# A change to a kernel

A Trainium2 kernel in raw Bass. Each change is traced through the code before it is run; then its result is given, and at the end why.

## The inputs

From the reference program:

~~~python
kernel_name = 'mk_gnn_preln_d1_gnn_r32_bc9a25'
~~~

The reference program's inputs, by name, type and shape:

~~~text
x: float32 [3125, 64]
src: int32 [53125]
dst: int32 [53125]
edge_attr_64: float32 [53125, 64]
L0_gnn_u: float32 [1, 16]
L0_gnn_W1a: float32 [128, 128]
L0_gnn_b1a: float32 [128]
L0_gnn_W1b: float32 [64, 128]
L0_gnn_b1b: float32 [64]
L0_gnn_W2a: float32 [128, 128]
L0_gnn_b2a: float32 [128]
L0_gnn_W2b: float32 [64, 128]
L0_gnn_b2b: float32 [64]
L0_gnn_Wr: float32 [64, 128]
L0_gnn_br: float32 [64]
~~~

## The kernel

This version passes the check below. Parts that the changes do not touch are left out, as marked.

~~~python
import math
from contextlib import ExitStack
import concourse.bass as bass
# ... lines 4 to 10 stand in the diff
        for fill in (128,) * 16 if kind == "O" else (TILE_A, TILE_B) * 8:
            lanes += [e + p if p < fill and e + p < E else -1 for p in range(128)]
            e += fill
    assert e >= E
    return lanes
def gnn_layer(nc, x_chunks, x, src_cols, dst, dst_blocks, dst_cols, edges_T, edges_rows, w_early, w_late, out):
    f32, i32, bf16, f32r = mybir.dt.float32, mybir.dt.int32, mybir.dt.bfloat16, mybir.dt.float32r
    ALU, ACT, AX = mybir.AluOpType, mybir.ActivationFunctionType, mybir.AxisListType
    N, D = x.shape
    HID = 128
    EP = edges_T.shape[1]
    GE, BE, K = 1024, 512, 8
    NG, NBK, NP = EP // GE, EP // BE, EP // GE // 2
# ... lines 24 to 30 stand in the diff
    UNIT, UNITS = TILE_A + TILE_B, K // 2
    assert (UNIT + NB) // 2 <= 128
# ... lines 33 to 39 stand in the diff
    KT = [K] * NG
    for v in (0, 1):
        KT[NG - 2 + v] = min(K, max(0, -(-(E_REAL - EDGE0[NP - 1] - v * GE) // 128)))
    LG = NG if KT[NG - 1] else NG - 1
    O_GROUPS = [g for g in range(LG) if ORDER[g // 2] == "O"]
    assert O_PAIRS[-1] == NP - 1 and KT[NG - 2] > 0
    PARTS = [UNITS if g in C_GROUPS else -(-KT[g] * 2 // K) for g in range(LG)]
# ... lines 47 to 53 stand in the diff
    assert window(0, 0) >= -PAD_L and max(window(i, blocks_of(i) - 1) for i in range(NP)) + 2 * WS <= N + PAD_R
    MAGIC = 1.5 * 2 ** 23
    EPS = 1e-5
    PAIRS = [5, 5, 2, 2, 2]
    PAIRED = [5, 5, 2]
    NPH, NCP = len(PAIRS), len(PAIRED)
# ... lines 60 to 69 left out
    C = [math.ceil((expected(ph) + 3.8 * math.sqrt(expected(ph))) / 128) for ph in range(NPH)]
# ... lines 71 to 73 left out
    BEGIN = [sum(C[:ph]) * NB * 128 for ph in range(NPH)]
    SLOTS = sum(C) * NB * 128
    SPILL = 2 * GE * max(PAIRS)
    RW, SW = HID + 16, HID + 2
    MARK, ONE, DEST = HID, HID + 1, HID + 2
    HW = DEST + 1
    CR = 3
    CU = UNITS * len(C_GROUPS)
    c_mean = [2 * UNITS * pairs * (UNIT / NB / 2 + 0.25) for pairs in PAIRED]
# ... lines 83 to 89 stand in the diff
    C_SLOTS = C_BEGIN[-1] + NB * C_CAP[-1] + CU * 128
    assert C_SLOTS < 2 ** 15
    XR, PR = 2, 2
    MIDDLE = 127.5
    SCALE = 256
# ... lines 95 to 100 left out
    ACT_FROM = 6
    EB, DB, WB, PB = 3, 4, 2, 4
    TPR = 12
    BUSY = 20
    RR = 4
# ... lines 106 to 116 left out
    def matmuls(v):
        kind, ph, b0, m = v
# ... lines 119 to 122 left out
    rounds = []
    after = [[] for _ in range(NG)]
    queues = [[v for v in sum_rounds if v[1] != NPH - 1], node_rounds]
    def ready(v, g):
        kind, ph = v[:2]
        return kind != "sum" or g >= END_GROUP[ph] + AFTER_PHASE[ph]
# ... lines 129 to 141 stand in the diff
        for queue in queues:
            while queue and ready(queue[0], g) and room >= matmuls(queue[0]):
                room -= matmuls(queue[0])
                after[g].append(len(rounds))
# ... lines 146 to 157 left out
    last_perm = [halves[1] for halves in perm_rounds]
    def last_touch(r):
        kind, ph, b0, m = rounds[r]
        return max([q for q in range(r) if rounds[q][0] == "sum" and rounds[q][2] < b0 + m and b0 < rounds[q][2] + rounds[q][3]],
                   default=None)
    with ExitStack() as ctx:
        def sb(name, shape, dt=f32):
            return ctx.enter_context(nc.sbuf_tensor(name, shape, dt))
# ... lines 166 to 196 left out
        stat = sb("stat", [BN, 4, NB])
        hT_all = sb("hT", [D + 1, PAD_L + N + PAD_R])
        hT = hT_all[:, PAD_L:PAD_L + N]
        xr = sb("xr", [BN, NB, D])
# ... lines 201 to 208 stand in the diff
        flag = sb("flag", [1, 1], i32)
        src_in = sb("src_in", [128, NG, K], i32)
        srcq = sb("srcq", [128, NG, K])
        mark = sb("mark", [128, NG, K])
# ... lines 213 to 220 left out
        dstb = sb("dstb", [128, DB // 2, GE], i32)
        eo = sb("eo", [128, EB, GE])
        pw = sb("pw", [128, WB, KW, HID])
        pay = sb("pay", [128, PB, K, RW])
# ... lines 225 to 231 stand in the diff
        x_lo = sb("x_lo", [TILE_A, XR, K, 128], f32r)
        perm = sb("perm", [TILE_A, PR, 4, 256], f32r)
        moved = sb("moved", [128, 2, 512])
        pwx = sb("pwx", [128, 2, KW, HW])
        near_c = sb("near_c", [128, NP, KW])
        place_one = sb("place_one", [128, 1])
# ... lines 238 to 244 stand in the diff
        picked = slot_t[:].rearrange("p k b -> p (k b)")[:, 0:NB * PK].rearrange("p (b k) -> p b k", b=NB)
        wx = sb("wx", [128, 2, PK])
        slot_x = sb("slot_x", [128, 2, PK])
        dest_x = sb("dest_x", [128, 2, PK])
# ... lines 249 to 278 left out
        dst_all = sb("dst_all", [128, NG * K], i32)
        bank = ctx.enter_context(nc.psum_tensor("bank", [128, 8, 512], f32))
        RANK_ALL = bank[:, 6, 0:(PK + 1) * NQ].rearrange("p (k b) -> p k b", b=NQ)
        RANK = RANK_ALL[:, 0:PK, :]
# ... lines 283 to 289 stand in the diff
            wm="weights_combined", we="combined_evacuated",
            oh="onehot_made", H="hidden_part_made", ev="hidden_part_relu", pos="slots_ready",
            rc="row_counts", rk="ranks_made", rkd="ranks_moved_on", rkf="ranks_checked",
            bc="windows_checked", bt="check_transposed", ct="counts_transposed", bd="least_count",
# ... lines 294 to 297 left out
        names.update(oha="onehot_made_by_scalar", ml="lanes_negated", sqo="distances_squared")
        S = {k: sem(v) for k, v in names.items()}
# ... lines 300 to 304 left out
        s_xe = [sem(f"paired_edges_loaded_{u}") for u in range(XR)]
        s_src, s_chk, s_dx = sem("src_loaded"), sem("check_loaded"), sem("dst_cols_loaded")
# ... lines 307 to 317 left out
        def region(ph, b, m):
            if ph >= NPH:
                p = ph - NPH
                first = C_BEGIN[p] + b * C_CAP[p]
                return pairs_dram[first:first + m * C_CAP[p], :].rearrange("(v p t) w -> p v (t w)", p=128, t=CT[p])
            first = BEGIN[ph] + b * C[ph] * 128
            return slots_dram[first:first + m * C[ph] * 128, :].rearrange("(v p t) w -> p v (t w)", p=128, t=C[ph])
        def round_tiles(r):
            kind, ph, b0, m = rounds[r]
# ... lines 327 to 332 left out
        def made(g):
            return PART0[g] + PARTS[g]
# ... lines 335 to 345 left out
        def ones_in(c):
            return 64 * (c % 2)
# ... lines 348 to 356 left out
        def _(sp):
# ... lines 358 to 389 left out
            def clear_chunks(p, piece):
# ... lines 391 to 393 left out
                sp.dma_start(per[b0:b1, C_LEAST[p]:, :].rearrange("b (p t) w -> p b (t w)", t=2),
                             zeros[0:n, :].unsqueeze(1).to_broadcast((n, b1 - b0, 4 * RW))).then_inc(s_cfill[p], 16)
# ... lines 396 to 403 left out
            sp.dma_start(hT[D:D + 1, ONES_EARLY:N].rearrange("o (a p) -> o a p", p=BN),
                         ones_row[:, 0:BN].unsqueeze(1).to_broadcast((1, (N - ONES_EARLY) // BN, BN))).then_inc(s_ones, 16)
# ... lines 406 to 409 left out
            load_edges(3)
            sp.wait_ge(S["zero"], 1)
            clear(0, 0)
# ... lines 413 to 419 stand in the diff
            clear(0, 3)
            load_edges(5)
            def load_round(r):
                kind, ph, b0, m = rounds[r]
# ... lines 424 to 472 left out
            for upto, parts in zip(OUT_AT, OUT_PARTS):
                hi = tails[upto - 1][1] + tails[upto - 1][2]
# ... lines 475 to 490 left out
        def _(pool):
            G = nc.gpsimd
            def count(t, pattern, first, down):
                return G.iota(t, pattern=pattern, base=first, channel_multiplier=down, allow_small_or_imprecise_dtypes=True)
# ... lines 495 to 500 left out
            pool.wait_ge(S["id"], 1)
            G.affine_select(out=ident[:], in_=ident[:], compare_op=ALU.not_equal, fill=1.0, base=0,
                            pattern=[[-1, 128]], channel_multiplier=1).then_inc(S["id"], 1)
            pool.wait_ge(S["id"], 2)
# ... lines 505 to 507 left out
            count(bucket_row[:], [[1, NQ]], 0, 0).then_inc(S["const"], 1)
            G.memset(all_rows[:], 1.0).then_inc(S["const"], 1)
# ... lines 510 to 512 left out
            G.memset(base[:, :, NB:NQ], float(SLOTS + SPILL)).then_inc(S["id"], 1)
            pool.wait_ge(S["id"], 3)
            G.affine_select(out=below[:], in_=below[:], compare_op=ALU.is_gt, fill=0.0, base=0,
                            pattern=[[1, 128]], channel_multiplier=-1).then_inc(S["const"], 1)
            for n in range(1, len(RUNS) - 1):
                last = lanes_from(n)
# ... lines 519 to 525 stand in the diff
            last.then_inc(S["late"], 1)
            pool.wait_ge(S["pad"], 1)
            for g in range(LG):
                if g in C_GROUPS:
                    c = C_GROUPS.index(g)
# ... lines 531 to 537 stand in the diff
                    continue
                n = O_GROUPS.index(g)
                u = n % PB
                if n == 2 * PAIRS_BEFORE_CLEAR:
                    pool.wait_ge(s_fill[0], 16 * len(CLEAR_PIECES))
                if n and n % 2 == 0 and n // 2 in STARTS:
                    pool.wait_ge(s_fill[STARTS.index(n // 2)], 16 * len(CLEAR_PIECES))
                pool.wait_ge(S["pos"], n + 1)
                pool.wait_ge(S["ev"], 1 if g == 0 else made(g))
                for k in range(KT[g]):
                    if g == 0 and k == K // 2:
                        pool.wait_ge(S["ev"], 2)
# ... lines 550 to 564 left out
        def _(dve):
            V = nc.vector
            done = [0]
            def link(ins):
                done[0] += 1
                ins.then_inc(S["v"], 1)
                dve.wait_ge(S["v"], done[0])
# ... lines 572 to 607 left out
            def ranks_a(j):
# ... lines 609 to 617 left out
                V.tensor_tensor(fours, twos_two[:, :, 0, :], twos_two[:, :, 1, :], ALU.add).then_inc(S["rc"], 1)
            def ranks_b(j):
                i = O_PAIRS[j]
                dve.wait_ge(S["rk"], j + 1)
# ... lines 622 to 628 stand in the diff
                    if n >= PB:
                        dve.wait_ge(s_sc[u], scatters_of(u, n))
                    V.tensor_copy(pay[:, u, :, MARK], mark[:, 2 * i + v, :])
                    V.tensor_copy(pos_i[:, u, :], pos[:, v * K:(v + 1) * K]).then_inc(S["pos"], 1)
# ... lines 633 to 642 left out
            def split_row(parts, row, unit, ready):
                link(V.tensor_scalar(parts[:], row, MAGIC * unit, -MAGIC * unit, ALU.add, ALU.add))
                V.tensor_tensor(parts[32:33, :], row[32:33, :], parts[32:33, :], ALU.subtract).then_inc(ready, 1)
            def late_lanes():
                dve.wait_ge(S["lane"], 2)
                link(V.tensor_scalar(lane[:, RUNS[1]:NP, :], lane[:, RUNS[1]:NP, :], 1.0 / PER_NODE, MAGIC, ALU.mult, ALU.add))
                link(V.tensor_scalar(lane[:, RUNS[1]:NP, :], lane[:, RUNS[1]:NP, :], -MAGIC, place[:], ALU.add, ALU.add))
                V.memset(one[:], 1.0)
                link(V.tensor_scalar(place_one[:], place[:], 1.0, None, ALU.add))
                V.tensor_scalar(near_c[:], lane[:], place_one[:], None, ALU.subtract)
# ... lines 653 to 659 stand in the diff
                V.tensor_scalar(slots_near, slot_no, -MIDDLE, None, ALU.add)
                V.memset(x_lo[:].bitcast(f32), 0.0)
                link(V.memset(pwx[:], 0.0))
                for s in range(2):
# ... lines 664 to 667 left out
                V.scalar_tensor_tensor(pwx[:, 1, :, ONE], place[:].to_broadcast((128, KW)), WS + SEEN - 0.5, pwx[:, 1, :, ONE], ALU.is_lt, ALU.mult
                                       ).then_inc(S["xw"], 1)
# ... lines 670 to 674 left out
            def chunk_steps(q):
# ... lines 676 to 681 left out
                link(V.scalar_tensor_tensor(steps_b, units, unit_p[0:UB, q:q + 1], steps_b, ALU.is_gt, ALU.mult))
                link(V.tensor_tensor(steps[:, q], steps_a, steps_b, ALU.add))
            def chunk_rows(r):
                kind, n, _, _ = rounds[r]
# ... lines 686 to 703 stand in the diff
                                dst_x[0:TILE_A, pair, lanes].unsqueeze(2).to_broadcast((TILE_A, K, SEEN)), ALU.is_equal)
                V.tensor_tensor(lo[:, :, edges_in(c)], staged[:, c % XR], hi[:, :, edges_in(c)].bitcast(f32), ALU.subtract).then_inc(S["xp"], 1)
            def unit_onehots(r):
                kind, c, half, _ = rounds[r]
# ... lines 708 to 713 left out
                V.tensor_tensor(perm[:, n % PR], slots_near[0:TILE_A].unsqueeze(1).to_broadcast((TILE_A, 4, 256)),
                                slot_x[0:TILE_A, c // 2 % 2, k:k + 4].unsqueeze(2).to_broadcast((TILE_A, 4, 256)), ALU.is_equal).then_inc(S["ohp"], 1)
            def take_row_counts(r):
                dve.wait_ge(S["ag"], r + 1)
                V.tensor_scalar(rows_m[:], bank[0:UNITS * NB, 4 + r % 2, 0:2], 0.5 + 2.0 ** -10, MAGIC, ALU.mult, ALU.add).then_inc(S["tk"], 1)
                dve.wait_ge(S["tk"], taken_by[r])
                V.tensor_scalar(rows_b[:], rows_m[:].unsqueeze(2).to_broadcast((UNITS * NB, 2, 128)), -MAGIC, None, ALU.add).then_inc(S["rb"], 1)
            def take_chunk_ranks(r):
                kind, n, _, _ = rounds[r]
                W = bank[:, 4 + r % 2, 0:NB * (PK + 1)].rearrange("p (b t) -> p b t", t=PK + 1)
                dve.wait_ge(S["ag"], r + 1)
                link(V.tensor_copy(c_carry[:], W[0:33, :, PK]))
                V.scalar_tensor_tensor(picked[:], W[:, :, 0:PK], -MIDDLE, eq_c[:], ALU.add, ALU.mult).then_inc(S["tk"], 1)
                dve.wait_ge(S["tk"], taken_by[r])
# ... lines 728 to 735 stand in the diff
                p = C_STARTS.index(n + 1) - 1
# ... lines 737 to 749 stand in the diff
                    dve.wait_ge(S["H"], made(O_GROUPS[n - EB]))
                for a in range(KW):
                    p = node_half(n)
                    V.tensor_scalar(eo[p, n % EB, a * HB:(a + 1) * HB], dstb[p, n % DB // 2, a * HB:(a + 1) * HB],
                                    lane[p, O_GROUPS[n] // 2, a:a + 1], None, ALU.is_equal).then_inc(S["oh"], 1)
            def hots(r):
                kind, ph, b0, m = rounds[r]
# ... lines 757 to 768 left out
            def summed(r):
                kind, ph, b0, m = rounds[r]
                return bank[0:BN, 4 + r % 2, 0:m * SW].rearrange("p (v w) -> p v w", w=SW)
            taken = set()
            def take(r):
                kind, ph, b0, m = rounds[r]
                if r in taken:
                    return
                taken.add(r)
                if kind == "perm":
                    return
                if kind == "ccount":
                    return take_row_counts(r)
                if kind == "crank":
                    return take_chunk_ranks(r)
                dve.wait_ge(S["ag"], r + 1)
                if kind == "sum":
                    if last_touch(r) is None:
                        dve.wait_ge(S["sz"], 1)
                    else:
                        dve.wait_ge(S["tk"], taken_by[last_touch(r)])
                    V.tensor_tensor(sums[:, b0:b0 + m, :], sums[:, b0:b0 + m, :], summed(r), ALU.add).then_inc(S["tk"], 1)
                elif kind == "h":
                    dve.wait_ge(s_xr, 16 * len(HALVES))
                    V.tensor_tensor(xr[:, b0:b0 + m, :], xr[:, b0:b0 + m, :], bank[0:BN, 4 + r % 2, 0:m * D].rearrange("p (b f) -> p b f", f=D),
                                    ALU.add).then_inc(S["tk"], 1)
# ... lines 795 to 829 stand in the diff
                link(V.tensor_reduce(bad[:, 3 + 2 * ph:4 + 2 * ph], region_fill[:, 0:NB], axis=AX.X, op=ALU.min))
                link(V.tensor_scalar(bad[:, 2 + 2 * ph:3 + 2 * ph], bad[:, 2 + 2 * ph:3 + 2 * ph], C[ph] * 128 + 0.5, None, ALU.is_gt))
                V.tensor_scalar(bad[:, 3 + 2 * ph:4 + 2 * ph], bad[:, 3 + 2 * ph:4 + 2 * ph], LEAST[ph] - 0.5, None, ALU.is_lt
                                ).then_inc(S["rkf"], 1)
# ... lines 834 to 838 left out
            def check_chunks(p):
# ... lines 840 to 844 left out
                link(V.tensor_scalar(bad[:, least:least + 1], bad[:, least:least + 1], SCALE * (C_LEAST[p] - 0.5), None, ALU.is_lt))
            def check_windows():
                dve.wait_ge(s_chk, 16)
                V.memset(beside_by[:, 0:1], float(1 - SEEN))
# ... lines 849 to 856 stand in the diff
            onehot(0)
            for i in range(NP):
                j = O_PAIRS.index(i) if i in O_PAIRS else None
                if i == 0:
                    link(V.tensor_scalar(mark[:], srci[:], 1.0, None, ALU.add))
                    V.memset(zeros[:, 2 * RW:], 0.0).then_inc(S["zero"], 1)
# ... lines 863 to 870 left out
                if i == 1:
# ... lines 872 to 874 left out
                    V.memset(sums[:], 0.0).then_inc(S["sz"], 1)
                    dve.wait_ge(S["const"], 4)
# ... lines 877 to 883 left out
                    chunk_steps(1)
                rounds_after(2 * i)
                if j is not None and j + 1 < len(O_PAIRS):
                    ranks_a(j + 1)
# ... lines 888 to 894 stand in the diff
                    take(r - 1)
            hots(NT0)
            take(NT0 - 1)
            dve.wait_ge(S["tk"], taken_by[NT0 - 1])
            link(V.tensor_reduce(bad[:, FIRST_BAD + 1:FIRST_BAD + 2], bad[:, 2:FIRST_BAD + 1], axis=AX.X, op=ALU.max))
            V.tensor_reduce(stat[:, 0, 0:1], sums[:, :, MARK], axis=AX.X, op=ALU.min).then_inc(S["bc"], 1)
            def take_tail(q):
# ... lines 902 to 905 left out
                V.tensor_tensor(tot[:, q % 2, 0:m, :], sums[:, b0:b0 + m, :], summed(r), ALU.add).then_inc(S["tk"], 1)
# ... lines 907 to 943 left out
            with dve.If(is_bad > 0):
# ... lines 945 to 950 left out
                for half in range(2):
# ... lines 952 to 957 left out
                    for b in range(NB):
                        last = V.tensor_copy(sums[:, b, half * 64:half * 64 + 65], slow_acc(b))
# ... lines 960 to 962 left out
                def step(ins):
# ... lines 964 to 981 left out
        def _(act):
            A = nc.scalar
            act.wait_ge(S["ones"], 1)
            A.activation(warm[:], place[0:1, :], ACT.Sqrt)
            def squares(part):
                b0, b1 = X_PARTS[part]
                act.wait_ge(S["xc"], part + 1)
                A.activation(ot[:, b0:b1, :], xc[:, b0:b1, :], ACT.Square).then_inc(S["sq"], 1)
                act.wait_ge(S["sq"], part + 1)
                A.activation(xc[:, b0:b1, :], xc[:, b0:b1, :], ACT.Relu).then_inc(S["rx"], 1)
            def deviation(part):
                b0, b1 = X_PARTS[part]
                act.wait_ge(S["var"], part + 1)
                A.activation(stat[:, 2, b0:b1], stat[:, 1, b0:b1], ACT.Sqrt).then_inc(S["sd"], 1)
            def evacuate_hT(part):
                for a in range(parts_after[part - 1] if part else 0, parts_after[part]):
                    b0, n = hT_parts[a]
                    act.wait_ge(S["hTt"], a + 1)
                    A.copy(hT[0:D, b0 * BN:(b0 + n) * BN], bank[0:D, 4 + a % 2, 0:n * BN]).then_inc(S["hTe"], 1)
            def copy_window(g):
                act.wait_ge(S["pw"], g // 2 + 1)
                if g in C_GROUPS:
                    c = C_GROUPS.index(g)
                    if c == 0:
                        act.wait_ge(S["xw"], 1)
# ... lines 1007 to 1013 stand in the diff
                    act.wait_ge(S["H"], made(O_GROUPS[n - WB]))
                p, blocks = node_half(n), blocks_of(g // 2)
                A.copy(pw[p, n % WB, 0:blocks, :], bank[p, 7, 0:blocks * HID].rearrange("p (k h) -> p k h", h=HID)).then_inc(S["pc"], 1)
            def relu(g):
# ... lines 1018 to 1021 left out
                for half in range(PARTS[g]):
# ... lines 1023 to 1025 left out
                    A.activation(pay[:, u, k0:k1, 0:HID], bank[:, part % HIDDEN_BANKS, 0:(k1 - k0) * HID].rearrange("p (k h) -> p k h", h=HID),
                                 ACT.Relu).then_inc(S["ev"], 1)
            def onehot(n):
                g = O_GROUPS[n]
                act.wait_ge(s_dst[n % DB], 16 * (n // DB + 1))
                act.wait_ge(S["H"], made(O_GROUPS[n - EB]))
                if n == ACT_FROM:
                    act.wait_ge(S["ml"], 1)
                    act.wait_ge(S["oh"], KW * ACT_FROM)
                p = node_half(n)
                for half in range(PARTS[g]):
                    for a in range(half * KW // 2, (half + 1) * KW // 2):
                        last = A.activation(eo[p, n % EB, a * HB:(a + 1) * HB], dstb[p, n % DB // 2, a * HB:(a + 1) * HB], ACT.Square,
                                            bias=minus_lane[p, g // 2, a:a + 1])
                    last.then_inc(S["sqo"], 1)
                    act.wait_ge(S["sqo"], 2 * (n - ACT_FROM) + half + 1)
                    e = eo[p, n % EB, half * GE // 2:(half + 1) * GE // 2]
                    A.activation(e, e, ACT.Relu, scale=-1.0, bias=one[p, :]).then_inc(S["oha"], 1)
            def round_features(c):
# ... lines 1045 to 1050 stand in the diff
                if n >= 2:
                    kind, c, half, _ = rounds[unit_round[n - 2]]
                    act.wait_ge(S["H"], PART0[C_GROUPS[c]] + 2 * half + 2)
                act.wait_ge(S["ag"], r + 1)
                A.copy(moved[:, n % 2, :], bank[:, 4 + r % 2, :]).then_inc(S["ep"], 1)
            def relu_unit(c, u):
                part = PART0[C_GROUPS[c]] + u
# ... lines 1058 to 1065 stand in the diff
                A.copy(w2r[:], bank[:, 4, 128:128 + D])
                A.activation(z_bias[:], bank[:, 4, 192:193], ACT.Identity, bias=b2a)
                A.activation(v_row[:], bank[0:1, 4, 320:320 + HID], ACT.Identity, scale=-1.0)
                A.copy(wl[D:D + 1, 576:576 + D], bank[D:D + 1, 4, 256:256 + D]).then_inc(S["we"], 1)
# ... lines 1070 to 1079 left out
            evacuate_hT(1)
            copy_window(2)
            copy_window(3)
            relu(2)
# ... lines 1084 to 1101 stand in the diff
                if g == 6:
                    late_weights()
                if g in O_GROUPS and g + 1 in C_GROUPS:
                    round_features(C_GROUPS.index(g + 1))
                if g + EB in O_GROUPS and O_GROUPS.index(g + EB) >= ACT_FROM:
                    onehot(O_GROUPS.index(g + EB))
            def mean(q):
# ... lines 1109 to 1112 left out
                for v in range(m):
                    last = A.activation(sbar[:, q % 2, v, :], tot[:, q % 2, v, 0:HID], ACT.Copy, scale=cnt[:, q % 2, v, 1:2])
                last.then_inc(S["sb"], 1)
# ... lines 1116 to 1152 left out
        def _(pe):
            T = nc.tensor
            I = ident
            pe.wait_ge(S["id"], 2)
            def transpose_h(part):
                pe.wait_ge(S["h"], part + 1)
                for a in range(parts_after[part - 1] if part else 0, parts_after[part]):
# ... lines 1160 to 1162 left out
                    for v in range(n):
                        last = T.transpose(bank[0:D, 4 + a % 2, v * BN:(v + 1) * BN], h[:, b0 + v, :], I[0:BN, 0:BN])
                    last.then_inc(S["hTt"], 1)
            def project_windows(i):
# ... lines 1167 to 1175 left out
                for c in range(blocks_of(i)):
                    n0 = PAD_L + window(i, c)
                    last = T.matmul(bank[:, 7, c * HID:(c + 1) * HID], hT_all[:, n0:n0 + 2 * WS], we_in[0:D + 1, :], start=True, stop=True,
# ... lines 1179 to 1197 left out
            def ranks_before(j):
# ... lines 1199 to 1204 left out
                for f in range(PK // 4):
                    last = count_on(RANK_ALL[:, 4 * f + 4:PK + 1, :], all_rows[:], fours[:, f:f + 1, :].to_broadcast((128, PK - 4 * f - 3, NQ)))
                last.then_inc(S["rk"], 1)
            def hidden(g):
# ... lines 1209 to 1213 left out
                pe.wait_ge(S["pc"], g + 1)
                for k in range(KT[g]):
                    a, part = k * KW // K, PART0[g] + k * 2 // K
                    if k % (K // 2) == 0 and part >= HIDDEN_BANKS:
                        pe.wait_ge(S["ev"], part - HIDDEN_BANKS + 1)
                    if k % (K // KW) == 0:
# ... lines 1220 to 1226 stand in the diff
                        last.then_inc(S["H"], 1)
            def paired_hidden(c, half):
                g = C_GROUPS[c]
                if c < 2 and half == 0:
                    pe.wait_ge(s_wx[c], 16)
                if half == 0:
                    pe.wait_ge(S["pc"], g + 1)
                n = perm_no[perm_rounds[c][half]]
                pe.wait_ge(S["ep"], n + 1)
                for u in (2 * half, 2 * half + 1):
                    part = PART0[g] + u
# ... lines 1238 to 1244 stand in the diff
                kind, ph, b0, m = rounds[r]
                if r == 0:
                    pe.wait_ge(S["we"], 1)
                if r >= 2 and rounds[r - 2][0] == "perm":
                    pe.wait_ge(S["ep"], copied_by[r - 2])
# ... lines 1250 to 1252 left out
                if kind == "sum":
                    pe.wait_ge(S["oh2"], sum_no[r] + 1)
                    for v in range(m):
                        for t in range(TB[ph]):
                            n = v * TB[ph] + t
                            last = T.matmul(o[0:BN, v * SW:(v + 1) * SW], oh2[:, r % 2, n, :], rows[:, sum_no[r] % RR, n, 0:SW],
                                            start=(t == 0), stop=(t == TB[ph] - 1), skip_group_check=True)
                elif kind == "perm":
# ... lines 1261 to 1264 left out
                    for u in range(2):
                        for part in (x_hi, x_lo):
                            for t, lanes in enumerate((TILE_A, TILE_B)):
                                last = T.matmul(o[:, 256 * u:256 * u + 256], part[0:lanes, c % XR, 4 * half + 2 * u + t, :],
                                                perm[0:lanes, n % PR, 2 * u + t, :], start=(part is x_hi and t == 0), stop=(part is x_lo and t == 1),
                                                skip_group_check=True)
                elif kind == "ccount":
                    pe.wait_ge(S["eqc"], ph + 1)
                    tiles = eq_c[:].rearrange("p b (u q t) -> p q t (b u)", q=2, t=2)
                    for q in range(2):
                        for t in range(2):
                            last = T.matmul(o[0:UNITS * NB, q:q + 1], tiles[:, q, t], all_rows[:, 0:1], start=(t == 0), stop=(t == 1),
                                            skip_group_check=True)
                elif kind == "crank":
                    pe.wait_ge(S["rb"], ph + 1)
                    pe.wait_ge(S["cw"], ph + 1)
                    W = o[:, 0:NB * (PK + 1)].rearrange("p (b t) -> p b t", t=PK + 1)
# ... lines 1282 to 1285 left out
                    for q in range(2):
                        last = count_on(W, rows_b[:, q, :], steps[:, q])
                elif kind == "h":
                    for v in range(m):
                        last = T.matmul(o[0:BN, v * D:(v + 1) * D], hT_bucket[:, b0 + v, :], wrh_bias, start=True, stop=True,
                                        skip_group_check=True)
                elif kind == "z":
                    last = T.matmul(o[:, 0:m * BN].rearrange("p (b i) -> p b i", i=BN), w2a_h, hT_bucket[0:D, b0:b0 + m, :],
# ... lines 1294 to 1301 stand in the diff
                j = O_PAIRS.index(i) if i in O_PAIRS else None
                for g in (2 * i, 2 * i + 1):
                    if g >= LG:
                        continue
# ... lines 1306 to 1336 left out
            def transposes(q):
# ... lines 1338 to 1343 left out
                for v in range(m):
                    last = T.transpose(bank[:, 7, v * BN:(v + 1) * BN], sbar[:, q % 2, v, :], I[0:BN, 0:BN])
# ... lines 1346 to 1356 left out
            def outs(q):
# ... lines 1358 to 1361 left out
                for v in range(m):
                    last = T.matmul(bank[0:BN, q % 2, v * D:(v + 1) * D], z1T[:, q % 2, v * BN:(v + 1) * BN], w2r[:], start=True, stop=True,
# ... lines 1364 to 1380 left out
            with pe.If(is_bad > 0):
# ... lines 1382 to 1386 left out
                for half in range(2):
                    def slow_tile(t, first):
# ... lines 1389 to 1394 left out
                        for b in range(NB):
                            last = T.matmul(slow_acc(b), s_onehot[:, b, :], s_row[:, half * 64:half * 64 + 65], start=(first and b % 7 == 0),
# ... lines 1397 to 1412 left out
def kernel(**inputs):
# ... lines 1414 to 1419 left out
    N, D = x.shape
# ... lines 1421 to 1423 left out
    EP = lanes.size
# ... lines 1425 to 1444 left out
    host = dict(
        x_chunks=x.reshape(25, 125, D).transpose(1, 0, 2), x=x, src_cols=srcp.reshape(-1, 128).T, dst=dstp,
        dst_blocks=blocks,
        dst_cols=dstp.reshape(-1, 128).T, edges_T=edges_T, edges_rows=edges_rows, w_early=w_early, w_late=w_late)
    arrays, args = {}, []
    for name, a in host.items():
        a = np.ascontiguousarray(a)
        arrays[f"in_{name}"] = a
        args.append(nc.dram_tensor(f"in_{name}", a.shape, mybir.dt.from_np(a.dtype), kind="ExternalInput").ap())
    args.append(nc.dram_tensor("out_0", x.shape, mybir.dt.float32, kind="ExternalOutput").ap())
# ... lines 1455 to 1457 left out
~~~

## The check

Each version is built for the chip and then run in the instruction-level simulator with its race detector on. The run must end, and the outputs must be finite and agree with the reference within bounds. A version can fail by a data race, a semaphore race, a deadlock, NaN or inf, wrong values, a read of memory that it has not written, or a refusal by the build. The simulator fills memory that was never written with NaN and refuses most reads of bytes that still belong to an earlier tile.

## Change 1, to the kernel above

~~~diff
--- before.py
+++ after.py
@@ -4,7 +4,7 @@
 from concourse import mybir
 ORDER = "OOOO" + "CCO" * 4 + "CO" * 4 + "OOOO"
 TILE_A, TILE_B = 116, 115
-LEADS = dict(O=25, C=2)
+LEADS = dict(O=17, C=21)
 def lane_edges(E):
     lanes, e = [], 0
     for kind in ORDER:
@@ -24,7 +24,7 @@
     E_REAL = 53125
     NB, BN = 25, 125
     NQ, PK = NB + 1, 2 * K
-    WS, HB = 64, 256
+    WS, HB = 64, 512
     KW = GE // HB
     PER_NODE = 17
     assert N * PER_NODE == E_REAL and NP == len(ORDER)
@@ -33,7 +33,7 @@
     O_PAIRS = [i for i in range(NP) if ORDER[i] == "O"]
     C_PAIRS = [i for i in range(NP) if ORDER[i] == "C"]
     C_GROUPS = [2 * i + v for i in C_PAIRS for v in (0, 1)]
-    BLOCK = [HB if kind == "O" else UNIT for kind in ORDER]
+    BLOCK = [HB if kind == "O" else 2 * UNIT for kind in ORDER]
     LEAD = [LEADS[kind] for kind in ORDER]
     EDGE0 = [2 * KW * sum(BLOCK[:i]) for i in range(NP + 1)]
     RUNS = [i for i in range(NP) if i == 0 or ORDER[i] != ORDER[i - 1]] + [NP]
@@ -47,7 +47,7 @@
     PART0 = [sum(PARTS[:g]) for g in range(LG + 1)]
     def window(i, c):
         return round((EDGE0[i] + c * BLOCK[i]) / PER_NODE) - LEAD[i]
-    PAD_L, PAD_R = 32, 96
+    PAD_L, PAD_R = 32, 112
     SEEN = WS - 2
     def blocks_of(i):
         return -(-KT[2 * i] * KW // K)
@@ -83,7 +83,7 @@
     c_dev = [math.sqrt(2 * UNITS * pairs * (UNIT / NB / 4 + 0.0625)) for pairs in PAIRED]
     CT = [math.ceil((c_mean[p] + 3.8 * c_dev[p]) / 128) for p in range(NCP)]
     C_CAP = [tiles * 128 for tiles in CT]
-    C_BEGIN = [CR * UNITS * 128 + NB * sum(C_CAP[:p]) for p in range(NCP)]
+    C_BEGIN = [UNITS * 128 + NB * sum(C_CAP[:p]) for p in range(NCP)]
     C_ROOM = [min(C_CAP[p], 32 * math.ceil((C_CAP[p] - c_mean[p] + 4.5 * c_dev[p]) / 32)) for p in range(NCP)]
     C_LEAST = [C_CAP[p] - C_ROOM[p] for p in range(NCP)]
     assert all(0 < room <= 256 for room in C_ROOM)
@@ -129,13 +129,15 @@
     room = 0
     for g in range(LG):
         kinds = "".join("C" if v in C_GROUPS else "O" for v in (max(g - 1, 0), g))
-        if g // 2 + 1 in C_PAIRS:
-            after[g].append(len(rounds))
-            rounds.append(("crank" if g % 2 else "ccount", C_PAIRS.index(g // 2 + 1), 0, 0))
         if g in C_GROUPS:
             for half in range(2):
                 after[g].append(len(rounds))
                 rounds.append(("perm", C_GROUPS.index(g), half, 0))
+        for n, i in enumerate(C_PAIRS):
+            for kind, step in (("ccount", max(6, 2 * i - 3)), ("crank", max(7, 2 * i - 2))):
+                if step == g:
+                    after[g].append(len(rounds))
+                    rounds.append((kind, n, 0, 0))
         if g < ROUNDS_FROM:
             continue
         room = min(MOST, room + (SHARES[kinds] if g >= FULL_FROM else EARLY_SHARE))
@@ -201,8 +203,8 @@
         lane = sb("lane", [128, NP, KW])
         minus_lane = sb("minus_lane", [128, NP, KW])
         one = sb("one", [128, 1])
-        cols_in = sb("cols_in", [NBK, 2, HB], i32)
-        col_stat = sb("col_stat", [NBK, 2, 2])
+        cols_in = sb("cols_in", [NBK, HB], i32)
+        col_stat = sb("col_stat", [NBK, 2])
         beside_by = sb("beside_by", [1, 4])
         beside_most = sb("beside_most", [1, 4])
         bad = sb("bad", [1, FIRST_BAD + 4])
@@ -225,7 +227,7 @@
         rows = sb("rows", [128, RR, TPR, RW])
         oh2 = sb("oh2", [128, 2, TPR, BN])
         flat_oh2 = oh2[:].rearrange("p r t i -> p (r t i)")
-        beside = flat_oh2[0:1, 0:16 * NP].rearrange("p (m v a e) -> p m v a e", m=2, v=2, a=2)
+        beside = flat_oh2[0:1, 0:4 * NP * KW].rearrange("p (m v e) -> p m v e", m=2, v=2)
         slot_no = flat_oh2[:, 0:256]
         staged = xs[0:TILE_A].rearrange("p b f -> p (b f)")[:, 0:XR * K * D].rearrange("p (r k f) -> p r k f", r=XR, f=D)
         x_hi = sb("x_hi", [TILE_A, XR, K, 128], f32r)
@@ -238,7 +240,8 @@
         dst_x = sb("dst_x", [128, 2, PK])
         pay2 = sb("pay2", [128, CR, UNITS, 2 * RW])
         pos_c = sb("pos_c", [128, CR, UNITS], i32)
-        spare = sb("spare", [128, CR, UNITS])
+        spare = sb("spare", [128, UNITS])
+        unit_first = sb("unit_first", [128, PK])
         src_b = sb("src_b", [128, PK], bf16)
         bucket_bt = sb("bucket_bt", [128, NB, PK], bf16)
         eq_c = sb("eq_c", [128, NB, PK], bf16)
@@ -283,7 +286,7 @@
         marks_near, marks_all, buckets_near, slots_near = bank[:, 3, 0:BN], bank[:, 3, 0:128], bank[:, 3, 128:128 + NQ], bank[:, 3, 256:512]
         HIDDEN_BANKS, Z_BANKS = 3, (2, 6)
         names = dict(
-            hp="hT_margins_zeroed", sz="sums_zeroed", eqc="chunk_buckets_compared", rb="chunk_rows_counted", cw="chunk_rows_moved_on", xhi="features_rounded", xp="features_ready", ohp="unit_onehots_made", ep="moved_copied", xw="paired_weights_set",  posc="chunk_rows_ready", late="chunk_constants_made", zero="zeros_made", pad="row_ends_set", id="identity_made", const="constants_made", v="vector_step",
+            hp="hT_margins_zeroed", sz="sums_zeroed", eqc="chunk_buckets_compared", rb="chunk_rows_counted", cw="chunk_rows_moved_on", xhi="features_rounded", xp="features_ready", ohp="unit_onehots_made", ep="moved_copied", xw="paired_weights_set",  late="chunk_constants_made", zero="zeros_made", pad="row_ends_set", id="identity_made", const="constants_made", v="vector_step",
             xc="x_centered", sq="squares", var="variance_made", sd="deviation", rx="relu_of_centered", h="h_made",
             hTt="h_transposed", hTe="hT_evacuated",
             lane="lanes_made", ones="ones_row_set", pw="window_projected", pc="window_copied",
@@ -413,7 +416,7 @@
             sp.dma_start(wl[:], w_late).then_inc(s_w[1], 16)
             load_dst(4)
             clear(0, 1)
-            sp.dma_start(cols_in[:].rearrange("p a e -> p (a e)"), dst_blocks).then_inc(s_chk, 16)
+            sp.dma_start(cols_in[:], dst_blocks).then_inc(s_chk, 16)
             load_edges(4)
             clear(0, 2)
             load_dst(5)
@@ -519,7 +522,8 @@
             last.then_inc(S["lane"], 1)
             count(marks[:], [[1, 128]], 1, 0).then_inc(S["const"], 1)
             count(slot_no.rearrange("p (h s) -> p h s", h=2), [[1, 2], [2, 128]], 0, 0)
-            count(spare[:], [[128 * UNITS, CR], [128, UNITS]], 0, 1)
+            count(spare[:], [[128, UNITS]], 0, 1)
+            count(unit_first[:], [[0, 2], [128, UNITS], [0, 2]], 0, 0)
             count(unit_row[:], [[1, K + 1], [0, 2]], 0, 0)
             for p in range(NCP):
                 last = count(c_first[:, p, :], [[C_CAP[p], NB]], C_BEGIN[p], 0)
@@ -531,7 +535,7 @@
                     u = c % CR
                     if c % 2 == 0 and c // 2 in C_STARTS:
                         pool.wait_ge(s_cfill[C_STARTS.index(c // 2)], 16 * len(CLEAR_PIECES))
-                    pool.wait_ge(S["posc"], c + 1)
+                    pool.wait_ge(S["ev"], made(g))
                     for k in range(UNITS):
                         pool.indirect_dma_start(out=pairs_dram[:, :], out_offset=bass.IndirectOffsetOnAxis(ap=pos_c[:, u, k:k + 1], axis=0),
                                                 in_=pay2[:, u, k, :], in_offset=None, bounds_check=None).then_inc(s_sc2[u], 16)
@@ -622,7 +626,6 @@
                 link(V.tensor_tensor(slot_t[:], RANK, eq_all[:, j % 2], ALU.mult))
                 link(V.tensor_copy(row_carry[:], RANK_ALL[0:33, PK, :]))
                 link(V.tensor_reduce(pos[:], slot_t[:], axis=AX.X, op=ALU.add))
-                places_due()
                 for v in (0, 1):
                     n = 2 * j + v
                     u = n % PB
@@ -653,7 +656,7 @@
                 V.tensor_scalar(minus_lane[:], lane[:], -1.0, None, ALU.mult).then_inc(S["ml"], 1)
             def chunk_marks():
                 dve.wait_ge(S["late"], 1)
-                V.memset(pay2[:].rearrange("p r u (h w) -> p (r u h) w", w=RW)[:, :, HW:RW], 0.0)
+                V.memset(pay2[:].rearrange("p r u (h w) -> p (r u h) w", w=RW)[:, :, SW:RW], 0.0)
                 V.tensor_copy(bucket_bt[:], bucket_row[:, 0:NB].unsqueeze(2).to_broadcast((128, NB, PK)))
                 link(V.tensor_scalar(c_first[:], c_first[:], float(SCALE), None, ALU.mult))
                 split_row(c_parts, c_first[:, 0, :], 2 * SCALE * SCALE, S["cw"])
@@ -686,18 +689,17 @@
                 i = C_PAIRS[n]
                 if n == 0:
                     dve.wait_ge(s_dx, 16)
-                V.tensor_tensor(dst_x[:, n % 2, :].rearrange("p (v c t) -> p v c t", v=2, t=2),
-                                dst_all[:, 2 * K * i:2 * K * i + PK].rearrange("p (v c t) -> p v c t", v=2, t=2),
-                                near_c[:, i, :].unsqueeze(1).unsqueeze(3).to_broadcast((128, 2, KW, 2)), ALU.subtract)
+                V.tensor_tensor(dst_x[:, n % 2, :].rearrange("p (v c t) -> p v c t", v=2, c=KW),
+                                dst_all[:, 2 * K * i:2 * K * i + PK].rearrange("p (v c t) -> p v c t", v=2, c=KW),
+                                near_c[:, i, :].unsqueeze(1).unsqueeze(3).to_broadcast((128, 2, KW, K // KW)), ALU.subtract)
                 link(V.tensor_copy(src_b[:], srcq[:, 2 * i:2 * i + 2, :].rearrange("p g k -> p (g k)")))
                 V.tensor_tensor(eq_c[:], src_b[:].unsqueeze(1).to_broadcast((128, NB, PK)), bucket_bt[:], ALU.is_equal).then_inc(S["eqc"], 1)
             def features(c):
-                g, e, pair = C_GROUPS[c], ones_in(c), c // 2 % 2
+                e, pair = ones_in(c), c // 2 % 2
                 lanes = slice(K * (c % 2), K * (c % 2) + K)
                 hi, lo = x_hi[:, c % XR], x_lo[:, c % XR]
                 dve.wait_ge(S["xhi"], c + 1)
                 dest = dest_x[0:TILE_A, pair, lanes]
-                V.tensor_copy(hi[:, :, e + SEEN], mark[0:TILE_A, g, :])
                 link(V.tensor_copy(hi[:, :, e + SEEN + 1], dest))
                 V.tensor_tensor(lo[:, :, e + SEEN + 1], dest, hi[:, :, e + SEEN + 1].bitcast(f32), ALU.subtract)
                 V.tensor_tensor(hi[:, :, e:e + SEEN], marks_all[0:TILE_A, e:e + SEEN].unsqueeze(1).to_broadcast((TILE_A, K, SEEN)),
@@ -728,8 +730,7 @@
                 link(V.tensor_reduce(wx[:, 0, :], picked[:].rearrange("p b t -> p t b"), axis=AX.X, op=ALU.add))
                 link(V.tensor_scalar(wx[:, 1, :], wx[:, 0, :], MAGIC * SCALE, -MAGIC * SCALE, ALU.add, ALU.add))
                 link(V.tensor_tensor(slot_x[:, n % 2, :], wx[:, 0, :], wx[:, 1, :], ALU.subtract))
-                link(V.scalar_tensor_tensor(dest_x[:, n % 2, :], slot_x[:, n % 2, :], SCALE / 2.0, wx[:, 1, :], ALU.mult, ALU.add))
-                V.tensor_scalar(dest_x[:, n % 2, :], dest_x[:, n % 2, :], 1.0 / SCALE, MIDDLE / 2, ALU.mult, ALU.add)
+                V.scalar_tensor_tensor(dest_x[:, n % 2, :], wx[:, 1, :], 1.0 / SCALE, unit_first[:], ALU.mult, ALU.subtract)
                 if n + 1 not in C_STARTS:
                     split_row(c_parts, c_carry[:], 2 * SCALE * SCALE, S["cw"])
                     return
@@ -737,13 +738,6 @@
                 check_chunks(p)
                 if p + 1 < NCP:
                     split_row(c_parts, c_first[:, p + 1, :], 2 * SCALE * SCALE, S["cw"])
-            def chunk_places(c):
-                dve.wait_ge(S["ev"], made(C_GROUPS[c]))
-                V.tensor_tensor(pos_c[:, c % CR, :], pay2[:, c % CR, :, DEST], spare[:, c % CR, :], ALU.max).then_inc(S["posc"], 1)
-            due = []
-            def places_due():
-                while due:
-                    chunk_places(due.pop(0))
             def onehot(n):
                 dve.wait_ge(s_dst[n % DB], 16 * (n // DB + 1))
                 if n >= EB:
@@ -795,35 +789,27 @@
                 elif kind == "z":
                     V.tensor_scalar(zh[:, b0 * BN:(b0 + m) * BN], bank[:, 4 + r % 2, 0:m * BN], z_bias[:], None, ALU.add).then_inc(S["tk"], 1)
                 else:
-                    seen = bank[0:1, 4 + r % 2, 0:4 * NBK].rearrange("p (m a i v h) -> p m a v i h", m=2, a=2, v=2, h=2)
-                    first = lane[0:1, :, :].rearrange("p i (h a) -> p a i h", a=2)
-                    for a in range(2):
-                        for v in range(2):
-                            near = first[:, a]
-                            V.tensor_tensor(beside[:, 0, v, a, :].rearrange("p (i h) -> p i h", h=2), seen[:, 0, a, v], near, ALU.subtract)
-                            last = V.tensor_tensor(beside[:, 1, v, a, :].rearrange("p (i h) -> p i h", h=2), near, seen[:, 1, a, v], ALU.subtract)
+                    seen = bank[0:1, 4 + r % 2, 0:2 * NBK].rearrange("p (m i v c) -> p m v i c", m=2, v=2, c=KW)
+                    near = lane[0:1, :, :]
+                    for v in range(2):
+                        V.tensor_tensor(beside[:, 0, v, :].rearrange("p (i c) -> p i c", c=KW), seen[:, 0, v], near, ALU.subtract)
+                        last = V.tensor_tensor(beside[:, 1, v, :].rearrange("p (i c) -> p i c", c=KW), near, seen[:, 1, v], ALU.subtract)
                     last.then_inc(S["tk"], 1)
                     dve.wait_ge(S["tk"], taken_by[r])
                     for v in (0, 1):
                         for c in range(-(-KT[NG - 2 + v] * KW // K), KW):
-                            link(V.memset(beside[:, :, v, c % 2, 2 * (NP - 1) + c // 2], -4.0 * N))
-                    link(V.tensor_reduce(beside_most[:], beside.rearrange("p m v a e -> p (m v) (a e)"), axis=AX.X, op=ALU.max))
+                            link(V.memset(beside[:, :, v, KW * (NP - 1) + c], -4.0 * N))
+                    link(V.tensor_reduce(beside_most[:], beside.rearrange("p m v e -> p (m v) e"), axis=AX.X, op=ALU.max))
                     link(V.tensor_tensor(beside_most[:], beside_most[:], beside_by[:], ALU.add))
                     link(V.tensor_reduce(bad[:, 0:1], beside_most[:], axis=AX.X, op=ALU.max))
                     link(V.tensor_scalar(bad[:, 0:1], bad[:, 0:1], 0.5, None, ALU.is_gt))
             def rounds_after(g):
                 for r in after[g]:
                     hots(r)
-                    if rounds[r][0] != "perm" or r in last_perm:
-                        places_due()
                     if r >= 1:
                         take(r - 1)
-                    if r in last_perm:
-                        due.append(last_perm.index(r))
                 if after[g] and rounds[after[g][-1]][0] in ("ccount", "crank"):
                     take(after[g][-1])
-                if g in O_GROUPS:
-                    places_due()
             def check_ranks(ph):
                 link(V.tensor_tensor(region_fill[:], row_carry[0:1, :], base[:, ph, :], ALU.subtract))
                 link(V.tensor_reduce(bad[:, 2 + 2 * ph:3 + 2 * ph], region_fill[:, 0:NB], axis=AX.X, op=ALU.max))
@@ -849,8 +835,8 @@
                 V.memset(beside_by[:, 1:2], float(1 - WS - SEEN))
                 V.memset(beside_by[:, 2:3], 0.0)
                 V.memset(beside_by[:, 3:4], float(WS))
-                V.tensor_reduce(col_stat[:, 0, :], cols_in[:], axis=AX.X, op=ALU.max)
-                V.tensor_reduce(col_stat[:, 1, :], cols_in[:], axis=AX.X, op=ALU.min).then_inc(S["bc"], 1)
+                V.tensor_reduce(col_stat[:, 0:1], cols_in[:], axis=AX.X, op=ALU.max)
+                V.tensor_reduce(col_stat[:, 1:2], cols_in[:], axis=AX.X, op=ALU.min).then_inc(S["bc"], 1)
             dve.wait_ge(S["const"], 2)
             link(V.tensor_copy(buckets_near, bucket_row[:]))
             ranks_a(0)
@@ -888,7 +874,6 @@
                 if j is not None and 2 * j + 2 < ACT_FROM:
                     onehot(2 * j + 2)
                 rounds_after(2 * i + 1)
-            places_due()
             for r in left_over:
                 hots(r)
                 if r >= 1:
@@ -1007,7 +992,7 @@
                     if c >= 2:
                         act.wait_ge(S["H"], made(C_GROUPS[c - 2]))
                     p = slice(ones_in(c), ones_in(c) + SEEN)
-                    A.copy(pwx[p, c % 2, :, 0:HID], bank[p, 7, :].rearrange("p (k h) -> p k h", h=HID)).then_inc(S["pc"], 1)
+                    A.copy(pwx[p, c % 2, :, 0:HID], bank[p, 7, 0:KW * HID].rearrange("p (k h) -> p k h", h=HID)).then_inc(S["pc"], 1)
                     return
                 n = O_GROUPS.index(g)
                 if n >= WB:
@@ -1045,6 +1030,7 @@
                 act.wait_ge(s_xe[c % XR], 16 * (c // XR + 1))
                 if c >= XR:
                     act.wait_ge(S["ag"], last_perm[c - XR] + 1)
+                A.copy(x_hi[:, c % XR, :, ones_in(c) + SEEN], mark[0:TILE_A, C_GROUPS[c], :])
                 A.copy(x_hi[:, c % XR, :, edges_in(c)], staged[:, c % XR]).then_inc(S["xhi"], 1)
             def copy_moved(r):
                 n = perm_no[r]
@@ -1058,8 +1044,10 @@
                 if u == 0 and c >= CR:
                     act.wait_ge(s_sc2[c % CR], chunk_scatters_of(c % CR, c))
                 act.wait_ge(S["H"], part + 1)
-                A.activation(pay2[:, c % CR, u, :].rearrange("p (h w) -> p h w", w=RW)[:, :, 0:HW],
-                             bank[:, part % HIDDEN_BANKS, 0:2 * HW].rearrange("p (h w) -> p h w", w=HW), ACT.Relu).then_inc(S["ev"], 1)
+                A.activation(pay2[:, c % CR, u, :].rearrange("p (h w) -> p h w", w=RW)[:, :, 0:SW],
+                             bank[:, part % HIDDEN_BANKS, 0:2 * HW].rearrange("p (h w) -> p h w", w=HW)[:, :, 0:SW], ACT.Relu)
+                A.activation(pos_c[:, c % CR, u:u + 1], bank[:, part % HIDDEN_BANKS, DEST:DEST + 1], ACT.Identity, bias=spare[:, u:u + 1]
+                             ).then_inc(S["ev"], 1)
             def late_weights():
                 act.wait_ge(S["wm"], 1)
                 A.copy(wc[:], bank[:, 4, 0:HID])
@@ -1084,18 +1072,22 @@
             squares(2)
             deviation(2)
             copy_window(4)
+            def own_windows_next(g):
+                return g + 2 in C_GROUPS
             for g in range(3, LG):
                 if g in C_GROUPS:
                     c = C_GROUPS.index(g)
                     if g + 1 in C_GROUPS:
                         round_features(c + 1)
+                    if not own_windows_next(g):
+                        copy_window(g + 2)
                     for r in perm_rounds[c]:
                         copy_moved(r)
                     for u in range(UNITS):
                         relu_unit(c, u)
                 else:
                     relu(g)
-                if g + 2 < LG:
+                if g + 2 < LG and (g in O_GROUPS or own_windows_next(g)):
                     copy_window(g + 2)
                 if g == 5:
                     evacuate_hT(2)
@@ -1220,7 +1212,7 @@
                         if n < ACT_FROM:
                             pe.wait_ge(S["oh"], KW * n + a + 1)
                         else:
-                            pe.wait_ge(S["oha"], 2 * (n - ACT_FROM) + a // 2 + 1)
+                            pe.wait_ge(S["oha"], 2 * (n - ACT_FROM) + 2 * a // KW + 1)
                     last = T.matmul(bank[:, part % HIDDEN_BANKS, (k % 4) * HID:(k % 4 + 1) * HID], eo[:, u, k * 128:(k + 1) * 128],
                                     pw[:, n % WB, a, :], start=True, stop=True, skip_group_check=True)
                     if k % (K // 2) == K // 2 - 1 or k == KT[g] - 1:
@@ -1238,7 +1230,7 @@
                     pe.wait_ge(S["ev"], part - HIDDEN_BANKS + 1)
                     for side in range(2):
                         first = 256 * (u % 2) + 128 * side
-                        last = T.matmul(bank[:, part % HIDDEN_BANKS, side * HW:(side + 1) * HW], moved[:, n % 2, first:first + 128], pwx[:, c % 2, u, :],
+                        last = T.matmul(bank[:, part % HIDDEN_BANKS, side * HW:(side + 1) * HW], moved[:, n % 2, first:first + 128], pwx[:, c % 2, u * KW // UNITS, :],
                                         start=True, stop=True, skip_group_check=True)
                     last.then_inc(S["H"], 1)
             def sum_round(r):
@@ -1294,8 +1286,8 @@
                                     start=True, stop=True, skip_group_check=True)
                 else:
                     pe.wait_ge(S["bc"], 1)
-                    for a in range(4):
-                        last = T.transpose(o[0:1, a * NBK:(a + 1) * NBK], col_stat[:, a // 2, a % 2:a % 2 + 1], I[0:NBK, 0:NBK])
+                    for a in range(2):
+                        last = T.transpose(o[0:1, a * NBK:(a + 1) * NBK], col_stat[:, a:a + 1], I[0:NBK, 0:NBK])
                 last.then_inc(S["ag"], 1)
             ranks_before(0)
             for i in range(NP):
~~~

### Trace

1. Hunks in order:
 - LEADS become O=17, C=21. HB becomes 512, so KW becomes 2. BLOCK for C becomes 2*UNIT. PAD_R becomes 112.
 - C_BEGIN keeps UNITS*128 spare rows of pairs_dram instead of CR*UNITS*128.
 - The schedule of "ccount" and "crank" rounds is rewritten.
 - cols_in, col_stat and beside lose a dimension. spare shrinks and unit_first is new. Semaphore posc goes.
 - The Pool scatter waits on ev. pay2 is cleared from SW.
 - dst_x is regrouped. The mark column of x_hi moves to ScalarE.
 - dest_x becomes one instruction. chunk_places and places_due go.
 - The beside check and its transposes follow KW.
 - relu_unit writes pos_c on ScalarE. copy_window is moved for some groups. The oha wait and the pwx index follow KW.

2. Geometry. EDGE0 steps 2*2*512 = 2048 for O and 2*2*462 = 1848 for C, as before. There are 16 O pairs and 12 C pairs. EDGE0[27] = 52896 leaves 229 edges, so KT[54] = 2, KT[55] = 0 and blocks_of(27) = 1. The last window starts at 3112 - 17 = 3095, and 3095 + 128 = 3223 <= 3125 + 112 = 3237. The first is -17 >= -32. Both assertions hold.

3. One-hots and indices at KW = 2. In hidden, a = k*2//8, that is 0 for k 0..3 and 1 for k 4..7. The oha wait is 2(n-6) + a + 1, and onehot on ScalarE increments once per half with one block per half, which matches. The DVE count is KW*n + a + 1 with two increments per n. paired_hidden uses u//2, giving blocks 0,0,1,1. dst_x is 2x2x4 = 16 lanes. This closes.

4. Destination arithmetic. Formerly dest was wx1/256 + slot/2, and an empty row took spare by max. Now lane k = 8v + 2u + t carries wx1/256 - 128u, and the activation adds p + 128u. An occupied even slot gives wx1/256 + p, the same row. An empty row gives 0 + p + 128u, a spare row. unit_first's pattern [0,2],[128,4],[0,2] yields 128u in that lane order. DEST is no longer passed through Relu, so a negative intermediate is harmless. The values agree.

5. Does ScalarE overwrite pos_c under a live scatter? relu_unit waits s_sc2[c % CR] at u == 0 for c >= CR, before both writes. The Pool waits `S["ev"], made(g)`, and the increment sits on the last of the two activations. Queues of ScalarE are FIFO by the Trainium skill's PSUM page, so the bank is read before PE's next ev wait passes. spare is made by Pool before `late`, which DVE awaits before the constants that the perm rounds need; PE and ag carry that on to ScalarE.

6. mark on ScalarE. mark is made at i == 0 on DVE under link. ScalarE reaches round_features(0) at g = 7, after H waits that need later DVE one-hots. The write follows the ag wait for c >= XR. Column e+SEEN of x_lo stays zero from the memset. This closes.

7. Spare rows. Scatters of c and c+1 use different s_sc2 and may be in flight together, since the reuse wait only reaches back CR = 3. Formerly their spare rows were at least 512 apart; now both write row p + 128u for empty pairs. Is this ordered? No printed wait orders c+1's scatter after c's, and the Trainium skill's DMA page says DMAs on one queue are not ordered. The rows hold no result, so values survive, but two writes to the same DRAM rows are unordered. Whether the detector follows run-time offsets is not printed.

8. The round schedule, by hand. C_PAIRS = 4, 5, 7, 8, 10, 11, 13, 14, 16, 18, 20, 22.
 - Pair 4 (n=0): ccount at max(6,5) = 6, crank at max(7,6) = 7.
 - Pair 5 (n=1): ccount at max(6,7) = 7, crank at max(7,8) = 8.
 - Pair 7: 11 and 12. Pair 8: 13 and 14. Pair 22: 41 and 42.
 So at g = 7 the loop appends crank 0 and then, directly, ccount 1. Every other pair has its own g. In the old schedule ccount 1 came at g = 8, and crank 0 had been taken by the end of g = 7, either by the closing take or by a following round's take(r - 1).

9. What does rounds_after(7) do with [crank 0, ccount 1]? The loop is `hots(r)` and then `take(r - 1)`.
 - r = crank 0: hots(crank 0), then take of ccount 0 or nothing if already taken.
 - r = ccount 1: hots(ccount 1) first. Its work is chunk_rows, whose body is fully printed: dst_x, src_b under link, then `V.tensor_tensor(eq_c[:], ...).then_inc(S["eqc"], 1)`. Only then take(crank 0), which holds `dve.wait_ge(S["ag"], r + 1)`.
 eq_c is a single buffer, `sb("eq_c", [128, NB, PK], bf16)`.

10. Who still reads eq_c? take_chunk_ranks(0) multiplies W by `eq_c[:]` to form picked, after the overwrite, so pair 4's ranks would be masked with pair 5's buckets. The PE rank counting of crank 0 (operand lines left out) follows rb 1 and cw 1 and counts chunk buckets, for which eq_c is the printed table. DVE's write of eq_c for n = 1 has no wait on crank 0's ag; the link inside chunk_rows only waits for DVE itself. PE cannot have finished by any printed wait, so read and write are unordered.

11. Could an unseen line close it? hots (757 to 768) is partly left out. The old schedule never placed a ccount right behind an untaken crank, so nothing printed demanded such a wait there. src_b is read only by DVE and dst_x alternates, so eq_c is the sole trouble.

12. The beside layout: 4*28*2 = 224 floats, bank columns 2*NBK = 110, two transposes of one column each. col_stat's halves are written before one bc increment. This closes.

13. Forecast. The leading fault is eq_c rewritten at g = 7 while PE's rank matmuls of crank 0 still may read it, with no wait between; it arises on every build of the schedule. The wrong mask in take_chunk_ranks would damage values afterwards, but the detector should meet the unordered access first. The shared spare rows are a second possible race of the same class.

Verdict before the run: it fails with a data race (chance of passing: 14 in 100).

### Result

The version failed with a data race.

~~~text
RaceCondition: Single-core race (core 0)
WRITE(eq_c) without proper synchronization with prior op READ(eq_c) which is PE instruction #151, but this WRITE is only synchronized with PE instructions through #133.
Prior Instruction I-5419 :  PE Matmult out=[dt.float32@bank_set+2560:[[4096, 128], [17, 25], [1, 16]]] in=[dt.bfloat16@eq_c_set:[[400, 128], [1, 400]], dt.bfloat16@below_set:[[128, 128], [1, 128]]] start_tensor_calc=False stop_tensor_calc=True tile_size=(128, 128) tile_position=(0, 0) 
Current Instruction I-1970 : DVE TensorTensor wait:S[vector_step]>=73 out=[dt.bfloat16@eq_c_set:[[400, 128], [1, 400]]] in=[dt.bfloat16@src_b_set:[[16, 128], [0, 25], [1, 16]], dt.bfloat16@bucket_bt_set:[[400, 128], [1, 400]]] op=AluOpType.is_equal  update:S[chunk_buckets_compared]++1
~~~

## Trying a fix

Steps 8 to 10 found this fault. The WRITE I-1970 on DVE is chunk_rows of ccount 1; the READ I-5419, PE instruction #151, is a rank matmul of crank 0, while DVE is synchronized only through PE #133. Taking crank 0 first protects that read and the mask that `picked` needs.

~~~diff
--- before.py
+++ after.py
@@ -806,4 +806,6 @@
             def rounds_after(g):
                 for r in after[g]:
+                    if r >= 1 and rounds[r][0] == "ccount":
+                        take(r - 1)
                     hots(r)
                     if r >= 1:
~~~

At g = 7 DVE now waits for crank 0's ag and forms `picked` before ccount 1 rewrites `eq_c`. The order of takes and the tk counts stay, since `taken` stops a second take. PE issues crank 0 ahead of ccount 1, so the earlier wait should close no cycle. The shared spare rows of step 7, the moved ScalarE copies and left-out lines could still hide a second fault. Chance of passing: 73 in 100.

The patched version failed with a data race.

~~~text
RaceCondition: Single-core race (core 0)
WRITE(pairs_dram) without proper synchronization with prior op WRITE(pairs_dram) that updates chunk_rows_scattered_0 to 16, but this WRITE only waited on chunk_rows_scattered_0 >= 0. Both are SDMA packets (numbered per (queue, engine) ring, over the whole run, in the order their producers registered them): prior is packet #64 on SWDGE queue 0 (qPoolDynamic) engine 14; current is packet #68 on SWDGE queue 0 (qPoolDynamic) engine 14: same ring (engine 14), but no packet from #64 up to (not including) #68 carries DMB or WB, and a bit on the later packet itself orders nothing before it. Remedy: DM [cut]
[cut]
~~~

### A second try, on top of the first

The eq_c race is gone; the second race that step 7 suspected now shows. The prior WRITE, packet #64, raises chunk_rows_scattered_0 to 16, so it is the first scatter of c = 0. The current WRITE, packet #68, waited for count 0; with UNITS = 4 scatters per c it is likely c = 1, k = 0. With `spare` reduced to [128, UNITS], the empty rows of both go to p + 128 * k, and on the same ring a write after a write is not ordered. The changed C_BEGIN and `spare` set this off. A completion wait or separate rows would repair it. Before c the Pool now waits for all 4 scatters of c - 1, hence of every earlier c. Separate rows would undo the smaller spare area and need another unit_first for each c % CR. The remedy's end is cut.

~~~diff
--- before.py
+++ after.py
@@ -537,4 +537,6 @@
                         pool.wait_ge(s_cfill[C_STARTS.index(c // 2)], 16 * len(CLEAR_PIECES))
                     pool.wait_ge(S["ev"], made(g))
+                    if c:
+                        pool.wait_ge(s_sc2[(c - 1) % CR], 16 * UNITS * ((c - 1) // CR + 1))
                     for k in range(UNITS):
                         pool.indirect_dma_start(out=pairs_dram[:, :], out_offset=bass.IndirectOffsetOnAxis(ap=pos_c[:, u, k:k + 1], axis=0),
~~~

The semaphore of c - 1 receives 64 per use, so 64 * ((c - 1) // 3 + 1) means that all its scatters have landed. Each wait rests only on DMAs already issued, so it adds no cycle. Within one c the four spare ranges stay disjoint. The remaining risk is a later fault in values or in left-out lines that these two races hid. Chance of passing: 77 in 100.

The patched version passed the check.

The last run confirms that the two waits together satisfy the check; the patched version was not run on a chip. The early `take(r - 1)` cures the `eq_c` fault. The Pool's wait closes the second race but orders more than that needs: only the empty rows of different chunks are written to the same places, yet every scatter of one chunk now waits for those of the chunk before. It gives up their overlap; the smaller spare area stays. Restoring CR ranges of spare rows, with tables to match, is another place to mend.

## Why change 1 failed

Two rules decide the case. An engine may rewrite a single buffer only once it is synchronized with the reads of that buffer on other engines, here by a wait before the rewrite. The first message shows this, and the Trainium skill's overview agrees: engines run in parallel and only semaphores order them. Before the change each ccount came at a later g than the crank before it, which had been taken by then.

On a chip the first fault would do harm: the mask in `picked` would belong to the wrong pair even when the matmuls win the race.

The second rule is that a write after an earlier write is not ordered within a ring, and nothing is ordered across DMA engines. The second message shows the first half. Before the change each of the CR buffers had its own spare rows, and `relu_unit` waited for a buffer's scatters before reusing it. The regions begin at C_BEGIN, behind the spare rows, so on a chip this race would leave the results alone by the printed lines.

The trace in hindsight. The forecast was right, and steps 8 to 10 decided it.

Step 12 is false in "bank columns 2*NBK = 110". EP is 28 * 2048 = 57344, so NBK is 112 and 2*NBK is 224; the layout still fits.

Steps 9 and 10 rested on left-out lines, the body of `hots` and the operands of the crank's matmuls. The first result settles both: the matmul in the message reads `eq_c`, and the `is_equal` write was issued without a wait that covers it.

Step 7 named the second fault and left open whether the detector follows run-time offsets. The run of the first try reported a race of two scatters into `pairs_dram`, which the first race had hidden.

To carry over. When a schedule of rounds is recomputed by formula, list every step where two rounds land together. For each single buffer that a round rewrites, check that the wait on the previous round's readers comes before the rewrite on the writing engine. When separate rows are merged into one set, even for values that nobody reads, check that a completion wait orders the DMAs that write them.
